# A change to a kernel

A Trainium2 kernel in raw Bass. Each change is traced through the code before it is run; then its result is given, and at the end why.

## The inputs

The reference program's inputs, by name, type and shape:

~~~text
x: float32 [8, 100, 256]
ctx_512: float32 [8, 1444, 64]
L0_xattn_Wq: float32 [256, 256]
L0_xattn_Wkv_expand: float32 [512, 64]
L0_xattn_Wout: float32 [256, 256]
L0_ffn_router_w: float32 [8, 256]
L0_ffn_gate_up_proj: float32 [8, 256, 1024]
L0_ffn_down_proj: float32 [8, 512, 256]
L0_ffn_shared_gate_w: float32 [256, 512]
L0_ffn_shared_up_w: float32 [256, 512]
L0_ffn_shared_down_w: float32 [512, 256]
L1_xattn_Wq: float32 [2048, 256]
L1_xattn_w_kc_q: float32 [16, 128, 192]
L1_xattn_w_kc_kv: float32 [16, 128, 64]
L1_xattn_W_qr: float32 [16, 192, 64]
L1_xattn_W_kr: float32 [16, 64, 64]
L1_xattn_Wo: float32 [256, 2048]
L1_ffn_w_gate: float32 [1024, 256]
L1_ffn_w_up: float32 [1024, 256]
L1_ffn_w_down: float32 [256, 1024]
L1_ffn_ln_weight: float32 [1024]
~~~

## The kernel

This version passes the check below. Parts that the changes do not touch are left out, as marked.

~~~python
from contextlib import ExitStack
import concourse.bass as bass
from concourse import mybir
F32 = mybir.dt.float32
F32R = mybir.dt.float32r
BF16 = mybir.dt.bfloat16
ALU = mybir.AluOpType
ACT = mybir.ActivationFunctionType
AX = mybir.AxisListType
B, S, D = 8, 100, 256
T = B * S
HT = T // 2
DC = D // 128
LC, CD = 1444, 64
NH, HD = 16, 16
HS = 32
HG = 4
NG = NH // HG
NE, FI = 8, 512
FM = FI // 128
QK, QB, RD = 128, 192, 64
KT = 12
KP = -(-LC // KT)
KL = LC - (KP - 1) * KT
GH = NH // 2
GQ = GH * S
MT = -(-NH * S // 128)
MN = 482
MSTART = (0, 481, 962)
F1 = 1024
FC = F1 // 128
SLOTS = NG * KT
LAG = 3
KEEP_AT, TURN_AT, SPREAD_AT = 3, 4, 5
X_SLOT = 0
KEY_SLOT = (8, 10, 12)
BIG_SLOT = (1, 4, 7, 10)
LAT_SLOT = (4, 7, 10, 12)
M_SLOT = (14, 18, 22, 24, 26, 28, 30, 32, 34, 36, 37, 39, 40)
MX_SLOT = 42
OUT_SLOT = 8
XQ_SLOT, GU_SLOT = 17, (19, 21)
SQ_SLOT, QH_SLOT = 22, (25, 27, 29, 31)
HQ_SLOT, DOWN_SLOT = 35, 38
X4_SLOT, H_NORM_SLOT = 10, 24
ROTATE_SLOT = (4, 5, 7, 8, 10, 11)
LN_EPS, RMS_EPS, Q_EPS, Q_MAX = 1e-5, 1e-6, 1e-5, 127.0
ROUND = 12582912.0
MASKED = -1e30
LO_ROW = 32
ITEMS = (NE + 1) * FM * 2
EBUF = 2
CHUNKS = (NE + 1) * FM
TERNARY_AFTER = (5, 7)
MEAN_ITEM = (14, 36, 53)
DOWN_LAG = 2
PT_BUF, PS_BUF = 3, 4
KV_BUF = 3
def key_rows(t):
    return KP if t < KL else KP - 1
def key_start(t):
    return t * KP if t <= KL else KL * KP + (t - KL) * (KP - 1)
def m_rows(i):
    return min(128, NH * S - 128 * i)
EARLY = 4
def max_bank(b, i):
    return 4 if b or (i > EARLY and i % 2) else 0
def groups_for(i):
    return (min(128 * (i + 1), NH * S) - 1) // HT + 1
def build(nc, x, ctx_in, wq0, wkv0, wout0, router, gate_up, down, sh_gate, sh_up, sh_down,
          wq1, kcq, kckv, wqr, wkr, wo1, fg, fu, fd, lnw, rope_q, rope_kc, rope_ks, out):
    with ExitStack() as ctx:
        def sem(name):
            return ctx.enter_context(nc.semaphore(name))
        total = 212544
        slab_at = -(-nc.sbuf_base // 64) * 64
        ctx.enter_context(nc.sbuf_tensor("slab", [128, total // 4 + 16], F32))
        cursor = [0]
        def size_of(shape, dt):
            n = 2 if dt == BF16 else 4
            for d in shape[1:]:
                n *= d
            return -(-n // 32) * 32
        def place(name, shape, dt=F32):
            at = cursor[0]
            cursor[0] += size_of(shape, dt)
            assert cursor[0] <= total, (name, cursor[0])
            return nc.alloc_sbuf_tensor_at(name, shape, dt, offset=slab_at + at)
# ... lines 89 to 112 left out
        eq = place("eq", [S, B, NE])
        cand = place("cand", [S, B, NE])
        score = place("score", [S, B, NE])
        order = place("order", [S, NE])
        mx0 = [place(f"mx0_{i}", [S, NH]) for i in range(2)]
        rec0 = place("rec0", [S, NH])
# ... lines 119 to 126 left out
        rstdh = place("rstdh", [S, 1])
        after_fixed = cursor[0]
        wkr_n = place("wkr_n", [CD, NH, RD])
        wqr_n = place("wqr_n", [QB // 2, 2 * NH, RD])
# ... lines 131 to 134 left out
        woT = [place(f"woT{i}", [QK, 2, D]) for i in range(2)]
        end_1 = cursor[0]
        cursor[0] = after_fixed
        wq1_n = place("wq1_n", [QK, NH, D])
        kcq_n = place("kcq_n", [QK, NH, QB])
        after_qb = cursor[0]
        fw = place("fw", [128, 2 * F1])
        fq = [place(f"fq{i}", [128, 2 * F1], BF16) for i in range(3)]
        end_2 = cursor[0]
        cursor[0] = after_fixed
        kv = [place(f"kv{i}", [KP, KT, 2 * CD + 1], F32R) for i in range(2)]
        craw = [place(f"craw{i}", [KP, KT, CD]) for i in range(2)]
        ropekc = place("ropekc", [KP, KT, CD])
        ropeks = place("ropeks", [KP, KT, CD])
        kcos = place("kcos", [KP, 2, CD])
        ksin = place("ksin", [KP, 2, CD])
        kraw = place("kraw", [KP, 2, CD])
        y = [place(f"y{i}", [S, D]) for i in range(2)]
        assert cursor[0] <= after_qb
        cursor[0] = after_qb
        kv += [place(f"kv{i}", [KP, KT, 2 * CD + 1], F32R) for i in range(2, KV_BUF)]
        ctu = place("ctu", [128, GQ])
        ct = place("ct", [128, GQ])
        lnw_b = place("lnw_b", [S, F1])
        sums = [place(f"sums{i}", [CD + 1, HT]) for i in range(2)]
        end_3 = cursor[0]
        after_stage = max(end_1, end_2, end_3)
        cursor[0] = after_stage
        xnT = place("xnT", [128, DC, T])
        xn = place("xn", [S, B, D])
        wqT = place("wqT", [128, DC, NG, 128])
        wkT = place("wkT", [CD, NG, 128])
        wvT = place("wvT", [CD, D])
        woutT = place("woutT", [128, DC, D])
        routerT = place("routerT", [128, DC, NE])
        ctx0T = place("ctx0T", [CD, T])
        qT = place("qT", [128, NG, T])
        kT = place("kT", [128, NG, T])
        vaug = place("vaug", [S, B, NH, HD + 1])
        sm = [place(f"sm{i}", [S, NH, S]) for i in range(2)]
        turned_once = cursor[0]
        wq_n = place("wq_n", [128, DC, D])
        wout_n = place("wout_n", [128, DC, D])
        router_n = place("router_n", [NE, D])
        cursor[0] = turned_once
        pT = place("pT", [S, NH, S])
        mask = place("mask", [S, S])
        turned_once = cursor[0]
        wkv_n = place("wkv_n", [128, 4, CD])
        ctx0 = place("ctx0", [S, B, CD])
        cursor[0] = turned_once
        oT = place("oT", [128, DC, S])
        ao = place("ao", [S, D])
        cursor[0] = after_stage + size_of([128, DC, T], F32)
        xh = place("xh", [128, DC, T], F32R)
        xl = place("xl", [128, DC, T], F32R)
        scB = place("scB", [128, NE, T])
        egu = [place(f"egu{i}", [128, DC, 2, FM, 128]) for i in range(EBUF)]
        edn = [place(f"edn{i}", [128, FM, D]) for i in range(EBUF)]
# ... lines 194 to 197 left out
        hf = place("hf", [128, HT])
        scT_at = cursor[0]
        hh = [place(f"hh{i}", [128, HT], F32R) for i in range(3)]
        hl = [place(f"hl{i}", [128, HT], F32R) for i in range(3)]
        cursor[0] = scT_at
        scT = place("scT", [128, T], F32R)
        cursor[0] = after_stage
        gs = [place(f"gs{i}", [128, HT]) for i in range(2)]
        sg = [place(f"sg{i}", [128, HT]) for i in range(2)]
        cursor[0] = after_stage + 3 * size_of([128, DC, T], F32)
        yT = place("yT", [128, DC, T])
        cursor[0] = after_stage
        khl = [place(f"khl{i}", [128, LC], F32R) for i in range(2)]
        kh1 = [place(f"kh1{i}", [CD + 1, LC], F32R) for i in range(2)]
# ... lines 212 to 230 left out
        ps = ctx.enter_context(nc.psum_tensor("ps", [128, 8, 512], F32))
# ... lines 232 to 245 left out
        qb_product, qb_kept_a, qb_kept_v = sem("qb_product"), sem("qb_kept_a"), sem("qb_kept_v")
        w_abs, w_mean, w_scaled, w_quant = sem("w_abs"), sem("w_mean"), sem("w_scaled"), sem("w_quant")
        fq_turned, fq_kept = sem("fq_turned"), sem("fq_kept")
        s0_done, s0_masked, s0_max, s0_shifted, s0_exp = (
            sem("s0_done"), sem("s0_masked"), sem("s0_max"), sem("s0_shifted"), sem("s0_exp"))
        p0_turned, p0_kept_a, p0_kept_v = sem("p0_turned"), sem("p0_kept_a"), sem("p0_kept_v")
        pv0_done, ao_ready, o0_turned, o0_kept, out0_done, x1_ready = (
            sem("pv0_done"), sem("ao_ready"), sem("o0_turned"), sem("o0_kept"), sem("out0_done"), sem("x1_ready"))
        var2_ready, rstd2_ready, xn2_ready, xn2_turned, xn2_kept = (
            sem("var2_ready"), sem("rstd2_ready"), sem("xn2_ready"), sem("xn2_turned"), sem("xn2_kept"))
        logits_done, top_ready, gate_ready, score_ready = (
            sem("logits_done"), sem("top_ready"), sem("gate_ready"), sem("score_ready"))
        sc_clear, sel_ready = sem("sc_clear"), sem("sel_ready")
        sc_turned, sc_kept, sc_spread, sc_spread_kept_a, sc_spread_kept_v = (
            sem("sc_turned"), sem("sc_kept"), sem("sc_spread"), sem("sc_spread_kept_a"), sem("sc_spread_kept_v"))
        xh_ready, xl_ready, wg_hi, wg_lo, wd_hi, wd_lo = (
            sem("xh_ready"), sem("xl_ready"), sem("wg_hi"), sem("wg_lo"), sem("wd_hi"), sem("wd_lo"))
        gu_done, gs_ready, silu_done, hf_ready, hh_ready, hl_ready, down_done = (
            sem("gu_done"), sem("gs_ready"), sem("silu_done"), sem("hf_ready"), sem("hh_ready"), sem("hl_ready"), sem("down_done"))
        y_kept_a, y_kept_v, y_turned, x2_ready = sem("y_kept_a"), sem("y_kept_v"), sem("y_turned"), sem("x2_ready")
        var3_ready, rstd3_ready, xn3_ready, x3_turned, x3_kept = (
            sem("var3_ready"), sem("rstd3_ready"), sem("xn3_ready"), sem("x3_turned"), sem("x3_kept"))
        kv_ready, k_turned, k_kept = (
            sem("kv_ready"), sem("k_turned"), sem("k_kept"))
        qbig_done, rope_done, q_done, q_hi, q_lo = (
            sem("qbig_done"), sem("rope_done"), sem("q_done"), sem("q_hi"), sem("q_lo"))
        m_done, m_reduced, max_ready, m_turned, m_kept = sem("m_done"), sem("m_reduced"), sem("max_ready"), sem("m_turned"), sem("m_kept")
        max_row = [sem(f"max_row{i}") for i in range(2)]
        s_done, ph_ready, pl_ready, pv_done = (
            sem("s_done"), sem("ph_ready"), sem("pl_ready"), sem("pv_done"))
        sums_kept, sums_turned, sums_inverted, c_kept, sum_spread, c_ready, o_done, x3_ready = (
            sem("sums_kept"), sem("sums_turned"), sem("sums_inverted"), sem("c_kept"), sem("sum_spread"), sem("c_ready"), sem("o_done"), sem("x3_ready"))
# ... lines 278 to 285 left out
        SET_UP = 7 + NE
        LG_AT = 400
        ST1 = 16
        block = ctx.enter_context(nc.Block())
        def load_expert(sp, e):
            g, d, s = egu[e % EBUF][:, :, :, :, :].rearrange("p c a m q -> p c a (m q)"), edn[e % EBUF], ld_e[e % EBUF]
            if e == 0:
                sp.dma_start(g[:, :, 0, :], sh_gate.rearrange("(c p) n -> p c n", p=128)).then_inc(s, 16)
                sp.dma_start(g[:, :, 1, :], sh_up.rearrange("(c p) n -> p c n", p=128)).then_inc(s, 16)
                sp.dma_start(d[:, :, :], sh_down.rearrange("(m p) n -> p m n", p=128)).then_inc(s, 16)
            else:
                sp.dma_start(egu[e % EBUF][:, :, :, :, :].rearrange("p c a m q -> p c (a m q)"),
                             gate_up[e - 1].rearrange("(c p) n -> p c n", p=128)).then_inc(s, 16)
                sp.dma_start(d[:, :, :], down[e - 1].rearrange("(m p) n -> p m n", p=128)).then_inc(s, 16)
        def load_ternary(sp, i):
            if i:
                sp.wait_ge(w_scaled, i)
            dst = fw[:, :].rearrange("p (r n) -> p r n", r=2 if i == 2 else FC)
            sp.dma_start(dst, (fg, fu, fd)[i].rearrange("(r p) n -> p r n", p=128)).then_inc(ld_f[i], 16)
        def expert_loaded(e):
            return 32 * (e // EBUF + 1) + (16 if e % EBUF == 0 else 0)
        def split_slot(k):
            i = k // 2 + (k % 2 == 0)
            return i if 2 <= i < CHUNKS else None
        def load_keys(sp, b):
            if b >= 2:
                sp.wait_ge(kv_ready, KT // 2 * (b - 1))
            c = craw[b % 2]
            sp.dma_start(c[0:KP - 1, :, :], ctx_in[b, 0:(KP - 1) * KT, :].rearrange("(p t) d -> p t d", t=KT)).then_inc(ld_craw[b % 2], 16)
            sp.dma_start(c[KP - 1:KP, 0:KL, :], ctx_in[b, (KP - 1) * KT:LC, :].rearrange("(p t) d -> p t d", t=KL)).then_inc(ld_craw[b % 2], 16)
        def store_y(sp, b):
            sp.wait_ge(y_ready, b + 1)
            sp.dma_start(out[b], y[b % 2][:, :]).then_inc(y_stored[b % 2], 16)
        @block.sync
        def _(sp):
# ... lines 321 to 348 left out
            for e in range(EBUF, NE + 1):
                sp.wait_ge(wg_lo, FM * (e - EBUF + 1))
                sp.wait_ge(wd_lo, FM * (e - EBUF + 1))
                load_expert(sp, e)
                if e in TERNARY_AFTER:
# ... lines 354 to 389 left out
        def norm_x4(pool, power, b):
            pool.wait_ge(var4_ready, b + 1)
            power(rstd4[:, :], veps4[:, :], S).then_inc(rstd4_ready, 1)
        def norm_h(pool, power, b):
            pool.wait_ge(varh_ready, b + 1)
            power(rstdh[:, :], vh[:, :], S).then_inc(rstdh_ready, 1)
        @block.gpsimd
        def _(pool):
            steps = [0]
            def step(ins):
                steps[0] += 1
                ins.then_inc(pool_step, 1)
                pool.wait_ge(pool_step, steps[0])
            def power(dst, src, rows):
                return nc.gpsimd.tensor_tensor(dst, src, mhalf[0:rows, 0:src.shape[1]], ALU.pow)
# ... lines 405 to 413 left out
            for e in range(NE):
                nc.gpsimd.memset(order[:, e:e + 1], float(NE - e)).then_inc(set_up, 1)
            step(nc.gpsimd.memset(mask[:, :], 0.0))
            nc.gpsimd.affine_select(out=mask[:, :], in_=mask[:, :], compare_op=ALU.is_ge, fill=MASKED,
# ... lines 418 to 421 left out
            for i in range(B + 2):
                if i < B:
                    pool.wait_ge(s0_max, i + 1)
                    nc.gpsimd.tensor_tensor(sm[i % 2][:, :, :], sm[i % 2][:, :, :],
                                            mx0[i % 2][:, :].unsqueeze(2).to_broadcast([S, NH, S]),
                                            ALU.subtract).then_inc(s0_shifted, 1)
                if i >= 2:
                    b = i - 2
                    pool.wait_ge(var2_ready, b + 1)
                    power(rstd[:, b:b + 1], veps[:, b:b + 1], S).then_inc(rstd2_ready, 1)
            pool.wait_ge(xn2_kept, B)
            pool.wait_ge(out0_done, B)
            nc.gpsimd.memset(scT[:, :].bitcast(F32), 0.0).then_inc(sc_clear, 1)
# ... lines 435 to 442 left out
            for i in range(3):
# ... lines 444 to 448 left out
                step(nc.gpsimd.tensor_scalar(fw[:, :], fw[:, :], -1.0, ROUND, ALU.max, ALU.add))
                nc.gpsimd.tensor_scalar(fq[i][:, :], fw[:, :], ROUND, None, ALU.subtract).then_inc(w_scaled, 1)
                pool.wait_ge(w_scaled, i + 1)
                pool.wait_ge(w_quant, 2 * i + 2)
# ... lines 453 to 461 left out
            for b in range(B):
                for s in range(SLOTS):
# ... lines 464 to 468 left out
                    nc.gpsimd.tensor_tensor(pl[k % PS_BUF][r, :], pt[k % PT_BUF][r, :], ph[k % PS_BUF][r, :].bitcast(F32),
                                            ALU.subtract).then_inc(pl_ready, 1)
                    if b and s == X4_SLOT:
                        pool.wait_ge(pl_ready, k + 1)
# ... lines 473 to 482 left out
        def _(pe):
            mm, turn = nc.tensor.matmul, nc.tensor.transpose
            def job_bank(n):
                if n >= 4:
                    pe.wait_ge(w_kept, n - 3)
                return ps[:, 4 + n % 4, :]
# ... lines 489 to 522 left out
            def proj_bank():
                if job >= 4:
                    pe.wait_ge(proj_kept_v if job % 2 else proj_kept_a, (job - 4) // 2 + 1)
                return ps[:, job % 4, :]
            for n in range(2):
                pe.wait_ge(w_kept, 8 + 2 * n)
                for g in range(NG):
# ... lines 530 to 534 left out
                    o = proj_bank()
                    mm(o[:, 0:HT], wkT[:, g, :], ctx0T[:, HT * n:HT * n + HT], start=True, stop=True).then_inc(proj_done, 1)
                    job += 1
            for b in range(B):
                o = proj_bank()
                mm(o[0:S, 0:D], ctx0T[:, S * b:S * b + S], wvT[:, :], start=True, stop=True).then_inc(proj_done, 1)
                job += 1
            pe.wait_ge(ld_st1, 32)
# ... lines 543 to 582 left out
            def logits(b):
                for c in range(DC):
                    last = mm(ps[0:S, 6, LG_AT + NE * b:LG_AT + NE * b + NE], xnT[:, c, S * b:S * b + S], routerT[:, c, :],
                              start=c == 0, stop=c == DC - 1)
                return last
            def qb_head(h):
                if h == 0:
                    pe.wait_ge(ld_st2, 32)
                for c in range(DC):
                    last = mm(ps[:, h % 4, QB * c:QB * c + QB], wq1_n[:, h, 128 * c:128 * c + 128], kcq_n[:, h, :],
                              start=True, stop=True)
                last.then_inc(qb_product, 1)
# ... lines 595 to 597 left out
            for step in range(B + 3):
# ... lines 599 to 611 left out
                if 1 <= step <= B:
                    b = step - 1
                    pe.wait_ge(s0_exp, b + 1)
                    for half in range(2):
# ... lines 616 to 619 left out
                        elif b:
                            pe.wait_ge(p0_kept_v, b)
                            if step >= 4:
                                pe.wait_ge(xn2_kept, step - 3)
                        for j in range(8):
                            last = turn(ps[0:S, 4 + j // 4, S * (j % 4):S * (j % 4) + S],
# ... lines 626 to 645 left out
                if step >= 3:
                    b = step - 3
                    pe.wait_ge(xn2_ready, b + 1)
                    if b:
                        pe.wait_ge(xn2_kept, b)
                    for c in range(DC):
                        last = turn(ps[:, 5, S * c:S * c + S], xn[:, b, 128 * c:128 * c + 128], ident[0:S, 0:S])
                    last.then_inc(xn2_turned, 1)
                if 2 <= step <= B + 1:
# ... lines 655 to 660 left out
                    last.then_inc(out0_done, 1)
            pe.wait_ge(xn2_kept, B)
            pe.wait_ge(ao_ready, B)
            for b in range(B - 3, B):
# ... lines 665 to 667 left out
            for b in range(B):
                last = turn(ps[0:NE, 4 + b // 4, S * (b % 4):S * (b % 4) + S], score[:, b, :], ident[0:S, 0:S])
            last.then_inc(sc_turned, 1)
            pe.wait_ge(sel_ready, 1)
            pe.wait_ge(sc_kept, 1)
            for e in range(NE):
                if e >= 2:
                    pe.wait_ge(sc_spread_kept_v if e % 2 else sc_spread_kept_a, e // 2)
                for n in range(2):
                    last = mm(ps[:, 4 + 2 * (e % 2) + n, 0:HT], sel[:, e:e + 1].to_broadcast([128, 128]),
                              scT[:, HT * n:HT * n + HT], start=True, stop=True)
                last.then_inc(sc_spread, 1)
            pe.wait_ge(sc_spread_kept_a, NE // 2)
            pe.wait_ge(sc_spread_kept_v, NE // 2)
            pe.wait_ge(qb_kept_a, NH // 2)
            pe.wait_ge(qb_kept_v, NH // 2)
            pe.wait_ge(xl_ready, 1)
            for k in range(ITEMS + DOWN_LAG):
                if k < ITEMS:
                    i, n = k // 2, k % 2
                    pe.wait_ge(wg_lo, i + 1)
                    if k >= 2:
                        pe.wait_ge(hf_ready, k - 1)
                    cols = slice(HT * n, HT * n + HT)
                    for a in range(2):
                        for c in range(DC):
                            hi, lo = wgh[i % 2][:, c, a, :], wgl[i % 2][:, c, a, :]
                            for p, (w, v) in enumerate(((hi, xh), (lo, xh), (hi, xl))):
                                last = mm(ps[:, 4 + 2 * a + n, 0:HT], w, v[:, c, cols],
                                          start=c == 0 and p == 0, stop=c == DC - 1 and p == 2)
                    last.then_inc(gu_done, 1)
                if k >= DOWN_LAG:
                    j = k - DOWN_LAG
                    i, n = j // 2, j % 2
                    pe.wait_ge(wd_lo, i + 1)
                    pe.wait_ge(hl_ready, j + 1)
                    for c in range(DC):
# ... lines 705 to 732 left out
            def turn_x3(b):
                pe.wait_ge(xn3_ready, b + 1)
                for c in range(DC):
                    last = turn(ps[:, 4, S * c:S * c + S], xn3[:, 128 * c:128 * c + 128], ident[0:S, 0:S])
                last.then_inc(x3_turned, 1)
# ... lines 738 to 765 left out
            def turn_keys(b, j):
                pe.wait_ge(kv_ready, KT // 2 * b + 2 * j + 2)
                if 3 * b + j:
                    pe.wait_ge(k_kept, 3 * b + j)
                if j == 0 and b >= 2:
                    pe.wait_ge(c_ready, NG * (b - 1))
                for t in range(4 * j, 4 * j + 4):
                    at = key_start(t) - key_start(4 * j)
                    last = turn(ps[:, 7, at:at + key_rows(t)], kv[b % KV_BUF][0:key_rows(t), t, 0:2 * CD].bitcast(F32),
                                ident[0:key_rows(t), 0:key_rows(t)])
                last.then_inc(k_turned, 1)
# ... lines 777 to 789 left out
            def turn_max(b):
                pe.wait_ge(tails_set, 2)
                pe.wait_ge(max_ready, b + 1)
                turn(ps[0:MT, 6, 0:128], nmx[b % 2][:, :], ident[:, :]).then_inc(m_turned, 1)
            def scores(k):
                b, c, t = k // SLOTS, k // KT % NG, k % KT
                if k % SLOTS == 0:
                    pe.wait_ge(max_row[b % 2], 32 * (b // 2 + 1))
                if k >= 2:
                    pe.wait_ge(ph_ready, k - 1)
                keys = slice(key_start(t), key_start(t) + key_rows(t))
                for lhs, rhs, first in ((khl[b % 2], qh[b % 2], True), (kh1[b % 2], ql[b % 2], False)):
                    last = mm(ps[0:key_rows(t), k % 2, 0:HT], lhs[:, keys], rhs[:, HT * c:HT * c + HT],
                              start=first, stop=not first)
                last.then_inc(s_done, 1)
            def values(k):
                b, t, q = k // SLOTS, k % KT, k // KT
                pe.wait_ge(ph_ready, k + 1)
                if t == 0 and q >= 2:
                    pe.wait_ge(c_kept, q - 1)
                r, bank = slice(0, key_rows(t)), ps[:, 2 + q % 2, 0:HT]
                w, hi, lo = kv[b % KV_BUF], ph[k % PS_BUF], pl[k % PS_BUF]
                mm(bank[0:CD + 1, :], w[r, t, CD:2 * CD + 1], hi[r, :], start=t == 0, stop=False)
                mm(bank[0:CD, :], w[r, t, 0:CD], hi[r, :], start=False, stop=False)
                pe.wait_ge(pl_ready, k + 1)
                mm(bank[0:CD + 1, :], w[r, t, CD:2 * CD + 1], lo[r, :], start=False, stop=t == KT - 1).then_inc(pv_done, 1)
            def turn_sums(q):
                pe.wait_ge(sums_kept, q + 1)
                if q:
                    pe.wait_ge(c_ready, q)
                if q % NG == 0 and q // NG + 1 < B:
                    pe.wait_ge(k_kept, 3 * (q // NG + 2))
                for i in range(HG):
                    last = mm(ps[0:S, 7, i:i + 1], sums[q % 2][CD:CD + 1, S * i:S * i + S], ones[CD:CD + 1, 0:1],
                              start=True, stop=True)
                last.then_inc(sums_turned, 1)
            def spread_sums(q):
                a = q % NG // 2
                pe.wait_ge(sums_inverted, q + 1)
                for i in range(HG):
                    last = mm(ps[CD * a:CD * a + CD, 7, S * i:S * i + S], inv[q % 2][:, i:i + 1].to_broadcast([S, CD]),
                              ident[0:S, 0:S], start=True, stop=True)
                last.then_inc(sum_spread, 1)
            def attention_out(b):
                pe.wait_ge(c_ready, NG * (b + 1))
                if b + 2 < B:
                    pe.wait_ge(q_lo, NG * (b + 2) + 2)
                for h in range(GH):
                    last = mm(ps[0:S, 6, 0:D], ct[:, S * h:S * h + S], bmat[:, h, :], start=h == 0, stop=h == GH - 1)
                last.then_inc(o_done, 1)
            def maxima_read(b, s):
                if b + 2 < B:
                    pe.wait_ge(m_reduced, 3 * (MT * (b + 2) + sum(x < s for x in M_SLOT)))
            def turn_xq(b):
                pe.wait_ge(xq_ready, b + 1)
                maxima_read(b, XQ_SLOT)
                o = ps[:, 4, :].bitcast(BF16)
                for c in range(DC):
                    last = turn(o[:, S * c:S * c + S], xq[:, 128 * c:128 * c + 128], ident_bf[0:S, 0:S])
                last.then_inc(xq_turned, 1)
# ... lines 850 to 865 left out
            def turn_hq(b):
                pe.wait_ge(hq_ready, b + 1)
                maxima_read(b, HQ_SLOT)
                o = ps[:, 4, :].bitcast(BF16)
                for f in range(FC):
                    last = turn(o[:, S * f:S * f + S], hq[:, 128 * f:128 * f + 128], ident_bf[0:S, 0:S])
                last.then_inc(hq_turned, 1)
            def ffn_down(b):
                pe.wait_ge(hq_kept, b + 1)
                maxima_read(b, DOWN_SLOT)
                for f in range(FC):
                    last = mm(ps[0:S, 5, 0:D], hqT[:, f, :], wdT[:, f, :], start=f == 0, stop=f == FC - 1)
                last.then_inc(down1_done, 1)
            def feed_forward_read(b, s):
                if s > XQ_SLOT:
                    pe.wait_ge(xq_kept, b + 1)
                if s > GU_SLOT[1]:
                    pe.wait_ge(h1_part, 2 * b + 2)
                if s > HQ_SLOT:
                    pe.wait_ge(hq_kept, b + 1)
                if s > DOWN_SLOT:
                    pe.wait_ge(y_ready, b + 1)
# ... lines 888 to 960 left out
        def _(act):
            def keep(dst, src, **more):
                return nc.scalar.activation(dst, src, ACT.Copy, **more)
# ... lines 964 to 1011 left out
            for step in range(B + 3):
# ... lines 1013 to 1019 left out
                    h = 2 * (step - 1)
                    act.wait_ge(qb_product, h + 1)
                    o = ps[:, h % 4, 0:DC * QB].rearrange("p (c q) -> p c q", c=DC)
                    keep(wqb[:, :, h, :], o[:, :, 0:128])
                    keep(wqt[:, :, h, :], o[:, :, 128:QB]).then_inc(qb_kept_a, 1)
                if step < B:
                    act.wait_ge(s0_shifted, step + 1)
                    nc.scalar.activation(sm[step % 2][:, :, :], sm[step % 2][:, :, :], ACT.Exp, scale=HD ** -0.5)\
                      .then_inc(s0_exp, 1)
                if 2 <= step <= B + 1:
                    act.wait_ge(o0_turned, step - 1)
                    keep(oT[:, :, :].rearrange("p c q -> p (c q)"), ps[:, 4, 0:DC * S]).then_inc(o0_kept, 1)
                if step >= 3:
                    b = step - 3
                    act.wait_ge(xn2_turned, b + 1)
                    keep(xnT[:, :, S * b:S * b + S], ps[:, 5, 0:DC * S].rearrange("p (c q) -> p c q", c=DC)).then_inc(xn2_kept, 1)
            act.wait_ge(top_ready, 1)
            nc.scalar.activation(gatev[:, :], top[:, :], ACT.Sigmoid).then_inc(gate_ready, 1)
            keep(xh[:, :, :], xnT[:, :, :]).then_inc(xh_ready, 1)
            def split_gate_up(i):
                e, m = i // FM, i % FM
                act.wait_ge(ld_e[e % EBUF], expert_loaded(e))
                if i >= 2:
                    act.wait_ge(gu_done, 2 * i - 2)
                keep(wgh[i % 2][:, :, :, :], egu[e % EBUF][:, :, :, m, :]).then_inc(wg_hi, 1)
            def split_down(i):
                e, m = i // FM, i % FM
                if i >= 2:
                    act.wait_ge(down_done, 2 * i - 2)
                keep(wdh[i % 2][:, :], edn[e % EBUF][:, m, :]).then_inc(wd_hi, 1)
            for i in range(2):
                split_gate_up(i)
                split_down(i)
            for e in range(0, NE, 2):
                act.wait_ge(sc_spread, e + 1)
                keep(scB[:, e, :].rearrange("p (n q) -> p n q", n=2), ps[:, 4:6, 0:HT]).then_inc(sc_spread_kept_a, 1)
            for k in range(ITEMS):
                i = split_slot(k)
                if i is not None:
                    (split_down if k % 2 else split_gate_up)(i)
                if k < 2 * FM:
                    act.wait_ge(gu_done, k + 1)
                    src = ps[:, 4 + k % 2, 0:HT]
                else:
                    act.wait_ge(gs_ready, k + 1 - 2 * FM)
                    src = gs[k % 2][:, :]
                nc.scalar.activation(sg[k % 2][:, :], src, ACT.Silu).then_inc(silu_done, 1)
                act.wait_ge(hf_ready, k + 1)
                if k >= 3:
                    act.wait_ge(down_done, k - 2)
                keep(hh[k % 3][:, :], hf[:, :]).then_inc(hh_ready, 1)
# ... lines 1071 to 1082 left out
            def keep_x3(b):
                act.wait_ge(x3_turned, b + 1)
                keep(x3T[:, :, :].rearrange("p c q -> p (c q)"), ps[:, 4, 0:DC * S]).then_inc(x3_kept, 1)
            def keep_q(b, g):
                k = NG * b + g
                act.wait_ge(q_done, k + 1)
                if g == 0 and b >= 2:
                    act.wait_ge(s_done, SLOTS * (b - 1))
                for p in (0, CD):
                    last = nc.scalar.activation(qh[b % 2][p:p + CD, HT * g:HT * g + HT], ps[0:CD, 6, 0:HT], ACT.Copy)
                last.then_inc(q_hi, 1)
            def keep_keys(b, j):
                act.wait_ge(k_turned, 3 * b + j + 1)
                if j == 0 and b >= 2:
                    act.wait_ge(s_done, SLOTS * (b - 1))
                k0 = key_start(4 * j)
                n = key_start(4 * j + 4) - k0
                keep(khl[b % 2][:, k0:k0 + n], ps[:, 7, 0:n])
                keep(kh1[b % 2][0:CD, k0:k0 + n], ps[CD:128, 7, 0:n]).then_inc(k_kept, 1)
            def keep_max(b):
                act.wait_ge(m_turned, b + 1)
                if b >= 2:
                    act.wait_ge(max_row[b % 2], 32 * (b // 2))
                nc.scalar.activation(nmr[b % 2][:, :], ps[0:MT, 6, 0:128], ACT.Copy).then_inc(m_kept, 1)
            def keep_context(q):
                act.wait_ge(pv_done, KT * (q + 1))
                if q >= 2:
                    act.wait_ge(sums_turned, q - 1)
                if q >= NG:
                    act.wait_ge(c_ready, q - NG + 1)
                keep(sums[q % 2][CD:CD + 1, :], ps[CD:CD + 1, 2 + q % 2, 0:HT]).then_inc(sums_kept, 1)
                a = q % NG // 2
                keep(ctu[CD * a:CD * a + CD, HT * (q % 2):HT * (q % 2) + HT], ps[0:CD, 2 + q % 2, 0:HT]).then_inc(c_kept, 1)
            def keep_xq(b):
                act.wait_ge(xq_turned, b + 1)
                o = ps[:, 4, :].bitcast(BF16)
                keep(xqT[:, :, :].rearrange("p c q -> p (c q)"), o[:, 0:DC * S]).then_inc(xq_kept, 1)
            def silu_gate(b):
                act.wait_ge(g_done, b + 1)
                if b:
                    act.wait_ge(hq_ready, b)
                nc.scalar.activation(sg1[:, :].rearrange("p (n q) -> p n q", n=2), ps[0:S, 5:7, :], ACT.Silu,
                                     scale=qsc[:, 2:3]).then_inc(silu1_done, 1)
            def square_h(b):
                act.wait_ge(h1_part, 2 * b + 2)
                nc.scalar.activation(sg1[:, :], h1[:, :], ACT.Square, accum_out=ssq[:, 0:1]).then_inc(h1_square, 1)
            def turn_hq(b):
                act.wait_ge(hq_turned, b + 1)
                o = ps[:, 4, :].bitcast(BF16)
                keep(hqT[:, :, :].rearrange("p f q -> p (f q)"), o[:, 0:FC * S]).then_inc(hq_kept, 1)
# ... lines 1133 to 1177 left out
        def _(dve):
            steps = [0]
            tt, ts, stt = nc.vector.tensor_tensor, nc.vector.tensor_scalar, nc.vector.scalar_tensor_tensor
            def step(ins):
                steps[0] += 1
                ins.then_inc(dve_step, 1)
                dve.wait_ge(dve_step, steps[0])
# ... lines 1185 to 1194 left out
            for b in range(B):
                ts(xn[:, b, :], x_sb[:, b, :], mv[:, b, 0:1], rstd[:, b:b + 1], ALU.subtract, ALU.mult).then_inc(xn_ready, 1)
            for job in range(1, 24, 2):
                dve.wait_ge(proj_done, job + 1)
# ... lines 1199 to 1212 left out
            dve.wait_ge(set_up, SET_UP)
            tt(sel[:, :], ident[:, 0:NE], ident[:, LO_ROW:LO_ROW + NE], ALU.add).then_inc(sel_ready, 1)
            for s in range(B + 3):
                if s < B:
# ... lines 1217 to 1219 left out
                    m = sm[s % 2]
                    tt(m[:, :, :].rearrange("p (i g) k -> p i g k", i=HG),
                       ps[0:S, 0:HG, 0:HT].rearrange("p i (g k) -> p i g k", g=NG),
                       mask[:, :].unsqueeze(1).unsqueeze(1).to_broadcast([S, HG, NG, S]), ALU.add).then_inc(s0_masked, 1)
                    dve.wait_ge(s0_masked, s + 1)
                    nc.vector.tensor_reduce(mx0[s % 2][:, :], m[:, :, :], AX.X, ALU.max).then_inc(s0_max, 1)
                if 1 <= s <= B:
                    b = s - 1
# ... lines 1228 to 1239 left out
                        dve.wait_ge(o0_turned, b)
                    o = ps[0:S, 6, 0:NH * (HD + 1)].rearrange("p (h d) -> p h d", d=HD + 1)
                    step(nc.vector.reciprocal(rec0[:, :], o[:, :, HD]))
                    tt(ao[:, :].rearrange("p (h d) -> p h d", d=HD), o[:, :, 0:HD],
                       rec0[:, :].unsqueeze(2).to_broadcast([S, NH, HD]), ALU.mult).then_inc(ao_ready, 1)
                if 2 <= s <= B + 1:
                    b = s - 2
                    dve.wait_ge(out0_done, b + 1)
                    tt(x_sb[:, b, :], x_sb[:, b, :], ps[0:S, 7, 0:D], ALU.add).then_inc(x1_ready, 1)
                    dve.wait_ge(x1_ready, b + 1)
                    step(nc.vector.bn_stats(stats[:, b, :], x_sb[:, b, :]))
                    step(nc.vector.bn_aggr(mv[:, b, :], stats[:, b, :]))
                    ts(veps[:, b:b + 1], mv[:, b, 1:2], LN_EPS, None, ALU.add).then_inc(var2_ready, 1)
                    dve.wait_ge(rstd2_ready, b + 1)
                    ts(xn[:, b, :], x_sb[:, b, :], mv[:, b, 0:1], rstd[:, b:b + 1], ALU.subtract, ALU.mult).then_inc(xn2_ready, 1)
            dve.wait_ge(logits_done, 1)
            lg = ps[0:S, 6, LG_AT:LG_AT + B * NE].rearrange("p (b e) -> p b e", e=NE)
            def over(v):
                return v.unsqueeze(2).to_broadcast([S, B, NE])
            nc.vector.tensor_reduce(top[:, :], lg, AX.X, ALU.max).then_inc(top_ready, 1)
            dve.wait_ge(top_ready, 1)
            step(tt(eq[:, :, :], lg, over(top[:, :]), ALU.is_equal))
            step(tt(cand[:, :, :], eq[:, :, :], order[:, :].unsqueeze(1).to_broadcast([S, B, NE]), ALU.mult))
            step(nc.vector.tensor_reduce(pick[:, :], cand[:, :, :], AX.X, ALU.max))
            step(tt(eq[:, :, :], cand[:, :, :], over(pick[:, :]), ALU.is_equal))
            dve.wait_ge(gate_ready, 1)
            tt(score[:, :, :], eq[:, :, :], over(gatev[:, :]), ALU.mult).then_inc(score_ready, 1)
            dve.wait_ge(sc_clear, 1)
            dve.wait_ge(sc_turned, 1)
            turned = ps[0:NE, 4:6, 0:HT]
            hi, lo = scT[0:NE, :], scT[LO_ROW:LO_ROW + NE, :]
            step(nc.vector.tensor_copy(hi.rearrange("p (n q) -> p n q", n=2), turned))
            tt(lo.rearrange("p (n q) -> p n q", n=2), turned, hi.bitcast(F32).rearrange("p (n q) -> p n q", n=2),
               ALU.subtract).then_inc(sc_kept, 1)
            dve.wait_ge(xh_ready, 1)
            tt(xl[:, :, :], xnT[:, :, :], xh[:, :, :].bitcast(F32), ALU.subtract).then_inc(xl_ready, 1)
            def split_gate_up(i):
                e, m = i // FM, i % FM
                dve.wait_ge(wg_hi, i + 1)
                tt(wgl[i % 2][:, :, :, :], egu[e % EBUF][:, :, :, m, :], wgh[i % 2][:, :, :, :].bitcast(F32),
                   ALU.subtract).then_inc(wg_lo, 1)
            def split_down(i):
                e, m = i // FM, i % FM
                dve.wait_ge(wd_hi, i + 1)
                tt(wdl[i % 2][:, :], edn[e % EBUF][:, m, :], wdh[i % 2][:, :].bitcast(F32), ALU.subtract).then_inc(wd_lo, 1)
            def weight_mean(i):
                dve.wait_ge(ld_f[i], 16)
                nc.vector.tensor_reduce(wcol[:, i:i + 1], fw[:, :], AX.X, ALU.add, apply_absolute_value=True)\
                  .then_inc(w_abs, 1)
                dve.wait_ge(w_mean, i + 1)
                step(ts(wmean[:, i:i + 1], wsum[:, i:i + 1], 1.0 / (F1 * D), Q_EPS, ALU.mult, ALU.max))
                nc.vector.reciprocal(winv[:, i:i + 1], wmean[:, i:i + 1]).then_inc(w_quant, 2)
            for i in range(2):
                split_gate_up(i)
                split_down(i)
            for e in range(1, NE, 2):
                dve.wait_ge(sc_spread, e + 1)
                nc.vector.tensor_copy(scB[:, e, :].rearrange("p (n q) -> p n q", n=2), ps[:, 6:8, 0:HT])\
                  .then_inc(sc_spread_kept_v, 1)
            for k in range(ITEMS):
                e, n = k // (2 * FM), k % 2
                if k in MEAN_ITEM:
                    weight_mean(MEAN_ITEM.index(k))
                if e == 0:
                    up = ps[:, 6 + n, 0:HT]
                else:
                    sc, up = scB[:, e - 1, HT * n:HT * n + HT], hf[:, :]
                    dve.wait_ge(gu_done, k + 1)
                    tt(gs[n][:, :], ps[:, 4 + n, 0:HT], sc, ALU.mult).then_inc(gs_ready, 1)
                    dve.wait_ge(hl_ready, k)
                    step(tt(hf[:, :], ps[:, 6 + n, 0:HT], sc, ALU.mult))
                dve.wait_ge(silu_done, k + 1)
                if k and e == 0:
                    dve.wait_ge(hl_ready, k)
                tt(hf[:, :], sg[n][:, :], up, ALU.mult).then_inc(hf_ready, 1)
                i = split_slot(k)
                if i is not None:
                    (split_down if k % 2 else split_gate_up)(i)
                dve.wait_ge(hh_ready, k + 1)
                tt(hl[k % 3][:, :], hf[:, :], hh[k % 3][:, :].bitcast(F32), ALU.subtract).then_inc(hl_ready, 1)
            for n in range(2):
                dve.wait_ge(down_done, ITEMS - 1 + n)
                nc.vector.tensor_copy(yT[:, 1, HT * n:HT * n + HT], ps[:, 2 + n, 0:HT]).then_inc(y_kept_v, 1)
            for b in range(B):
                dve.wait_ge(y_turned, b + 1)
                tt(x_sb[:, b, :], x_sb[:, b, :], ps[0:S, 4 + b % 4, 0:D], ALU.add).then_inc(x2_ready, 1)
                dve.wait_ge(x2_ready, b + 1)
                last = nc.vector.bn_stats(stats[:, b, :], x_sb[:, b, :])
# ... lines 1328 to 1333 left out
            def norm_x3(b):
                if b:
                    dve.wait_ge(x3_turned, b)
                ts(xn3[:, :], x_sb[:, b, :], mv[:, b, 0:1], rstd[:, b:b + 1], ALU.subtract, ALU.mult).then_inc(xn3_ready, 1)
            def rope(b, g):
                k = NG * b + g
# ... lines 1340 to 1343 left out
                for j in range(2):
                    tt(o[:, j, :, :], ps[:, 4, 0:HT].rearrange("p (i q) -> p i q", i=HG),
                       ropeq[:, j, :].unsqueeze(1).to_broadcast([128, HG, S]), ALU.mult)
                for j in range(2):
                    for a in range(2):
                        last = tt(o[CD * j:CD * j + CD, 2, a:HG:2, :],
                                  ps[CD * a:CD * a + CD, 5, 0:HT // 2].rearrange("p (i q) -> p i q", i=HG // 2),
                                  ropeq[CD * a:CD * a + CD, 2 + j, :].unsqueeze(1).to_broadcast([CD, HG // 2, S]), ALU.mult)
                last.then_inc(rope_done, 1)
            def low_q(b, g):
                k = NG * b + g
                cols = slice(HT * g, HT * g + HT)
                dve.wait_ge(q_hi, k + 1)
                tt(ql[b % 2][0:CD, cols], ps[0:CD, 6, 0:HT], qh[b % 2][0:CD, cols].bitcast(F32), ALU.subtract).then_inc(q_lo, 1)
            def reduce_max(b, i):
                w = m_rows(i)
                if i == 0 and b:
                    dve.wait_ge(max_ready, b)
                for n in range(3):
                    dve.wait_ge(m_done, 3 * (MT * b + i) + n + 1)
                    nc.vector.tensor_reduce(nm3[0:w, i, n:n + 1], ps[0:w, max_bank(b, i) + n, 0:MN], AX.X, ALU.max)\
                      .then_inc(m_reduced, 1)
            def join_max(b):
                dve.wait_ge(m_reduced, 3 * MT * (b + 1))
                if b >= 2:
                    dve.wait_ge(m_turned, b - 1)
                nc.vector.tensor_reduce(nmx[b % 2][:, :], nm3[:, :, :], AX.X, ALU.max, negate=True).then_inc(max_ready, 1)
            def invert_sums(q):
                dve.wait_ge(sums_turned, q + 1)
                if q >= 2:
                    dve.wait_ge(sum_spread, q - 1)
                nc.vector.reciprocal(inv[q % 2][:, :], ps[0:S, 7, 0:HG]).then_inc(sums_inverted, 1)
            def divide(q):
                dve.wait_ge(sum_spread, q + 1)
                dve.wait_ge(c_kept, q + 1)
                if q >= NG and q % NG == 0:
                    dve.wait_ge(o_done, q // NG)
                a = q % NG // 2
                p, cols = slice(CD * a, CD * a + CD), slice(HT * (q % 2), HT * (q % 2) + HT)
                tt(ct[p, cols], ctu[p, cols], ps[p, 7, 0:HT], ALU.mult).then_inc(c_ready, 1)
            def residual(b):
                dve.wait_ge(o_done, b + 1)
                tt(x_sb[:, b, :], x_sb[:, b, :], ps[0:S, 6, 0:D], ALU.add).then_inc(x3_ready, 1)
                dve.wait_ge(x3_ready, b + 1)
                step(nc.vector.bn_stats(stats4[:, :], x_sb[:, b, :]))
                step(nc.vector.bn_aggr(mv4[:, :], stats4[:, :]))
                ts(veps4[:, :], mv4[:, 1:2], LN_EPS, None, ALU.add).then_inc(var4_ready, 1)
            def quantise_x(b):
# ... lines 1392 to 1402 left out
                ts(qsc[:, 3:4], qsc[:, 4:5], 1.0 / Q_MAX, wmean[0:S, 1:2], ALU.mult, ALU.mult)
                ts(xq[:, :], xn4[:, :], ROUND, Q_MAX, ALU.subtract, ALU.min).then_inc(xq_ready, 1)
            def hidden(b, half):
                dve.wait_ge(silu1_done, b + 1)
                dve.wait_ge(u_done, 2 * b + half + 1)
                cols = slice(512 * half, 512 * half + 512)
                stt(h1[:, cols], ps[0:S, 4, :], qsc[:, 3:4], sg1[:, cols], ALU.mult, ALU.mult).then_inc(h1_part, 1)
            def hidden_norm(b):
                dve.wait_ge(h1_square, b + 1)
                ts(vh[:, :], ssq[:, 0:1], 1.0 / F1, RMS_EPS, ALU.mult, ALU.add).then_inc(varh_ready, 1)
            def quantise_h(b, part):
# ... lines 1414 to 1424 left out
                else:
                    if b:
                        dve.wait_ge(hq_turned, b)
                    ts(hq[:, :], h1[:, :], ROUND, Q_MAX, ALU.subtract, ALU.min).then_inc(hq_ready, 1)
            def result(b):
                dve.wait_ge(down1_done, b + 1)
                if b >= 2:
                    dve.wait_ge(y_stored[b % 2], 16 * (b // 2))
                stt(y[b % 2][:, :], ps[0:S, 5, 0:D], qsc[:, 0:1], x_sb[:, b, :], ALU.mult, ALU.add).then_inc(y_ready, 1)
# ... lines 1434 to 1493 left out
def rope_tables():
    import numpy as np
    def table(length, dim):
        inv = (np.float32(1.0) / np.power(np.float32(10000.0), np.arange(0, dim, 2, dtype=np.float32) / np.float32(dim))).astype(np.float32)
        f = np.arange(length, dtype=np.float32)[:, None] * inv[None, :]
        return np.repeat(np.sin(f), 2, axis=-1), np.repeat(np.cos(f), 2, axis=-1)
# ... lines 1500 to 1505 left out
    rope_q[:, 2] = np.tile(cos_q[:, 128:QB].T, (2, 1))
    rope_q[:, 3] = np.tile(turned[:, 128:QB].T, (2, 1))
# ... lines 1508 to 1510 left out
_INS = ['x', 'ctx_512', 'L0_xattn_Wq', 'L0_xattn_Wkv_expand', 'L0_xattn_Wout', 'L0_ffn_router_w',
# ... lines 1512 to 1514 left out
def kernel(**inputs):
# ... lines 1516 to 1522 left out
    for name in _INS + list(tables):
        a = _np.ascontiguousarray(tables[name] if name in tables else inputs[name])
        arrays[f"in_{name}_dram"] = a
        args.append(nc.dram_tensor(f"in_{name}_dram", a.shape, _mybir.dt.from_np(a.dtype), kind="ExternalInput").ap())
    args.append(nc.dram_tensor("out_0_dram", (B, S, D), F32, kind="ExternalOutput").ap())
# ... lines 1528 to 1531 left out
~~~

## The check

Each version is built for the chip and then run in the instruction-level simulator with its race detector on. The run must end, and the outputs must be finite and agree with the reference within bounds. A version can fail by a data race, a semaphore race, a deadlock, NaN or inf, wrong values, a read of memory that it has not written, or a refusal by the build. The simulator fills memory that was never written with NaN and refuses most reads of bytes that still belong to an earlier tile.

## Change 1, to the kernel above

~~~diff
--- before.py
+++ after.py
@@ -161,13 +161,14 @@
         after_stage = max(end_1, end_2, end_3)
         cursor[0] = after_stage
         xnT = place("xnT", [128, DC, T])
-        xn = place("xn", [S, B, D])
         wqT = place("wqT", [128, DC, NG, 128])
         wkT = place("wkT", [CD, NG, 128])
         wvT = place("wvT", [CD, D])
         woutT = place("woutT", [128, DC, D])
         routerT = place("routerT", [128, DC, NE])
         ctx0T = place("ctx0T", [CD, T])
+        cursor[0] = max(cursor[0], after_stage + 3 * size_of([128, DC, T], F32))
+        xn = place("xn", [S, B, D])
         qT = place("qT", [128, NG, T])
         kT = place("kT", [128, NG, T])
         vaug = place("vaug", [S, B, NH, HD + 1])
@@ -258,8 +259,8 @@
         sc_clear, sel_ready = sem("sc_clear"), sem("sel_ready")
         sc_turned, sc_kept, sc_spread, sc_spread_kept_a, sc_spread_kept_v = (
             sem("sc_turned"), sem("sc_kept"), sem("sc_spread"), sem("sc_spread_kept_a"), sem("sc_spread_kept_v"))
-        xh_ready, xl_ready, wg_hi, wg_lo, wd_hi, wd_lo = (
-            sem("xh_ready"), sem("xl_ready"), sem("wg_hi"), sem("wg_lo"), sem("wd_hi"), sem("wd_lo"))
+        xl_ready, wg_hi, wg_lo, wd_hi, wd_lo = (
+            sem("xl_ready"), sem("wg_hi"), sem("wg_lo"), sem("wd_hi"), sem("wd_lo"))
         gu_done, gs_ready, silu_done, hf_ready, hh_ready, hl_ready, down_done = (
             sem("gu_done"), sem("gs_ready"), sem("silu_done"), sem("hf_ready"), sem("hh_ready"), sem("hl_ready"), sem("down_done"))
         y_kept_a, y_kept_v, y_turned, x2_ready = sem("y_kept_a"), sem("y_kept_v"), sem("y_turned"), sem("x2_ready")
@@ -681,7 +682,7 @@
             pe.wait_ge(sc_spread_kept_v, NE // 2)
             pe.wait_ge(qb_kept_a, NH // 2)
             pe.wait_ge(qb_kept_v, NH // 2)
-            pe.wait_ge(xl_ready, 1)
+            pe.wait_ge(xl_ready, B)
             for k in range(ITEMS + DOWN_LAG):
                 if k < ITEMS:
                     i, n = k // 2, k % 2
@@ -1032,10 +1033,11 @@
                 if step >= 3:
                     b = step - 3
                     act.wait_ge(xn2_turned, b + 1)
-                    keep(xnT[:, :, S * b:S * b + S], ps[:, 5, 0:DC * S].rearrange("p (c q) -> p c q", c=DC)).then_inc(xn2_kept, 1)
+                    o = ps[:, 5, 0:DC * S].rearrange("p (c q) -> p c q", c=DC)
+                    keep(xnT[:, :, S * b:S * b + S], o)
+                    keep(xh[:, :, S * b:S * b + S], o).then_inc(xn2_kept, 1)
             act.wait_ge(top_ready, 1)
             nc.scalar.activation(gatev[:, :], top[:, :], ACT.Sigmoid).then_inc(gate_ready, 1)
-            keep(xh[:, :, :], xnT[:, :, :]).then_inc(xh_ready, 1)
             def split_gate_up(i):
                 e, m = i // FM, i % FM
                 act.wait_ge(ld_e[e % EBUF], expert_loaded(e))
@@ -1047,12 +1049,12 @@
                 if i >= 2:
                     act.wait_ge(down_done, 2 * i - 2)
                 keep(wdh[i % 2][:, :], edn[e % EBUF][:, m, :]).then_inc(wd_hi, 1)
+            for e in range(0, NE, 2):
+                act.wait_ge(sc_spread, e + 1)
+                keep(scB[:, e, :].rearrange("p (n q) -> p n q", n=2), ps[:, 4:6, 0:HT]).then_inc(sc_spread_kept_a, 1)
             for i in range(2):
                 split_gate_up(i)
                 split_down(i)
-            for e in range(0, NE, 2):
-                act.wait_ge(sc_spread, e + 1)
-                keep(scB[:, e, :].rearrange("p (n q) -> p n q", n=2), ps[:, 4:6, 0:HT]).then_inc(sc_spread_kept_a, 1)
             for k in range(ITEMS):
                 i = split_slot(k)
                 if i is not None:
@@ -1252,6 +1254,11 @@
                     ts(veps[:, b:b + 1], mv[:, b, 1:2], LN_EPS, None, ALU.add).then_inc(var2_ready, 1)
                     dve.wait_ge(rstd2_ready, b + 1)
                     ts(xn[:, b, :], x_sb[:, b, :], mv[:, b, 0:1], rstd[:, b:b + 1], ALU.subtract, ALU.mult).then_inc(xn2_ready, 1)
+                if s >= 3:
+                    b = s - 3
+                    dve.wait_ge(xn2_kept, b + 1)
+                    own = slice(S * b, S * b + S)
+                    tt(xl[:, :, own], xnT[:, :, own], xh[:, :, own].bitcast(F32), ALU.subtract).then_inc(xl_ready, 1)
             dve.wait_ge(logits_done, 1)
             lg = ps[0:S, 6, LG_AT:LG_AT + B * NE].rearrange("p (b e) -> p b e", e=NE)
             def over(v):
@@ -1271,8 +1278,6 @@
             step(nc.vector.tensor_copy(hi.rearrange("p (n q) -> p n q", n=2), turned))
             tt(lo.rearrange("p (n q) -> p n q", n=2), turned, hi.bitcast(F32).rearrange("p (n q) -> p n q", n=2),
                ALU.subtract).then_inc(sc_kept, 1)
-            dve.wait_ge(xh_ready, 1)
-            tt(xl[:, :, :], xnT[:, :, :], xh[:, :, :].bitcast(F32), ALU.subtract).then_inc(xl_ready, 1)
             def split_gate_up(i):
                 e, m = i // FM, i % FM
                 dve.wait_ge(wg_hi, i + 1)
@@ -1289,13 +1294,13 @@
                 dve.wait_ge(w_mean, i + 1)
                 step(ts(wmean[:, i:i + 1], wsum[:, i:i + 1], 1.0 / (F1 * D), Q_EPS, ALU.mult, ALU.max))
                 nc.vector.reciprocal(winv[:, i:i + 1], wmean[:, i:i + 1]).then_inc(w_quant, 2)
-            for i in range(2):
-                split_gate_up(i)
-                split_down(i)
             for e in range(1, NE, 2):
                 dve.wait_ge(sc_spread, e + 1)
                 nc.vector.tensor_copy(scB[:, e, :].rearrange("p (n q) -> p n q", n=2), ps[:, 6:8, 0:HT])\
                   .then_inc(sc_spread_kept_v, 1)
+            for i in range(2):
+                split_gate_up(i)
+                split_down(i)
             for k in range(ITEMS):
                 e, n = k // (2 * FM), k % 2
                 if k in MEAN_ITEM:
~~~

### Trace

1. The diff, hunk by hunk.
 - Placement: `xn` moves from just behind `xnT` to behind `ctx0T`, with the cursor raised to at least `after_stage + 3 * size_of(...)`. `wqT`, `wkT`, `wvT`, `woutT`, `routerT`, `ctx0T` move down; `qT` and what follows move a little.
 - Semaphores: `xh_ready` is dropped.
 - Tensor engine: `xl_ready` is awaited at `B` = 8 instead of 1.
 - Activation: `xh` is now kept per batch from bank 5 at steps 3 to 10, and `xn2_kept` rides on that second copy. The whole-tensor `xh` copy goes.
 - Activation: the `scB` loop goes ahead of the first two splits.
 - Vector: a new block at `s >= 3` writes `xl` for batch `s - 3`; the late whole `xl` and its `xh_ready` wait go.
 - Vector: the `scB` loop goes ahead of the first splits.

2. New addresses, in bytes per partition from `after_stage`. `xnT` is 2·800·4 = 6400, at 0..6400. `wqT` is 4096, at 6400..10496. `wkT` is 2048, to 12544. `wvT` is 1024, to 13568. `woutT` is 2·256·4 = 2048, at 13568..15616. `routerT` is 64, at 15616..15680. `ctx0T` is 3200, to 18880. The cursor is raised to 19200, and `xn` takes 19200..27392. `qT` begins at 27392; it was at 27072, so the shift is 320 bytes. The end of the region depends on left-out placements, so no total is formed.

3. The overlay. `cursor[0] = after_stage + size_of([128, DC, T], F32)` puts `xh` at 6400..12800 and `xl` at 12800..19200. `scB` begins at 19200. So `xh` covers `wqT`, `wkT` and the first 256 bytes of `wvT`; `xl` covers the rest of `wvT`, all of `woutT`, all of `routerT` and `ctx0T`.

4. Does the early `xh` write hurt a live reader? `wqT`, `wkT` and `wvT` serve the projections, whose jobs on the tensor engine precede `for step in range(B + 3)`. The first `xh` write waits for `xn2_turned` 1, issued at step 3 by that same engine, whose matmuls complete in program order according to the Trainium skill. That closes `xh`. `ctx0T` closes likewise, since its printed readers are in the projection loops.

5. Are `woutT` and `routerT` dead when `xl` begins? `routerT` is read by `logits(b)`: `routerT[:, c, :]`. For the last three batches the loop `for b in range(B - 3, B):` follows the step loop, after `pe.wait_ge(xn2_kept, B)` and `pe.wait_ge(ao_ready, B)`; its body is left out, but it is where the last batches' logits belong, since `logits(7)` needs `xnT` of batch 7, kept only at `xn2_kept` 8, and `logits_done` is awaited by the vector engine right after its step loop. `woutT` is the turned output weight of the first attention; the matmuls ending in `out0_done` at steps 2 to 9 are left out in part, yet no other turned weight of that layer has the role.

6. Which bytes does each `xl` trip write? Batch b, chunk 0 writes 12800 + 400b to 13200 + 400b; chunk 1 writes 3200 higher.
 - b = 0 (s = 3): 12800..13200 and 16000..16400, in `wvT` and `ctx0T`. No harm.
 - b = 1 (s = 4): 13200..13600, including the first 32 bytes of `woutT`.
 - b = 5 (s = 8): 14800..15200, inside `woutT`.
 - b = 7 (s = 10): 15600..16000, including the end of `woutT` and all 64 bytes of `routerT`.

7. Is the b = 7 write ordered after `logits(7)`? The vector engine's last trip has `dve.wait_ge(xn2_kept, 8)` and then the `tt` into `xl`. Its wait for `logits_done` comes only after the loop. The tensor engine also waits for `xn2_kept` 8, then `ao_ready` 8, long met. Both engines are released by the same increment and then touch `routerT`: one reads, one writes. No increment from the reader is awaited by the writer, nor the reverse: `xl_ready` is awaited only before the expert items. Nothing orders them. The logits of batch 7 cannot run earlier, because their left operand is written by the copy in front of that increment.

8. And `woutT`? At s = 8 the vector engine passes `out0_done` 7, produces `xn2_ready` 7, waits for `xn2_kept` 6 and writes `xl` batch 5. The tensor engine at step 9 has no softmax turn (`1 <= step <= B` fails), waits for `xn2_ready` 7 and `xn2_kept` 6, and then issues the output product for batch 7, whose `ao` was made earlier in s = 8. Again the write and the read follow the same signals with no edge between them, as far as the printed lines show. Also, batch 1's write at s = 4 spoils eight columns of `woutT`, while output products for batches 3 to 7 are still to come. Nothing reloads it, so the values would be wrong too.

9. Could the old order have been protecting this? The removed `xl` line stood after `sc_kept`, hence after `logits_done` and `out0_done` 8; the old `xh` copy stood after `top_ready`, also behind `logits_done`. The removal dropped `dve.wait_ge(xh_ready, 1)` and, with the move, these implied waits too. The placement hunk saves `xn` from the overlay, but not the two weights.

10. Remaining places. `xl` for batch b reads `xnT` and `xh` after `xn2_kept` b+1, which is attached to the second copy; the Trainium skill gives ScalarE a strict FIFO, and the first copy precedes the signalling one. `xh` is written and read with F32R and `bitcast(F32)` as before. Bank 5 is read twice before the increment, and the next turn waits on `xn2_kept`.

11. `scB` at 19200 now lies over `xn` and `qT`. Its first write follows `sc_spread`, which follows `score_ready` and all the turns of `xn`; that order holds through the tensor engine's queue. The reordered `scB` loops need only `sc_spread`, and the tensor engine's spread loop needs `sc_spread_kept_*` but no split, so no cycle forms. `xl_ready` counts to 8 with eight increments from one engine.

12. Weighing: the `routerT` conflict at batch 7 is unordered on every schedule, and the `woutT` conflict at batch 5 is likewise. Wrong attention outputs from the spoiled `woutT` are also certain but show only in the final comparison, whereas the race detector works during the run. The forecast is a data race on SBUF between the vector engine's `xl` writes and the tensor engine's weight reads.

Verdict before the run: it fails with a data race (chance of passing: 4 in 100).

### Result

The version read memory that it had not written, or went out of bounds.

~~~text
RuntimeError: Attempt to read data for sbuf tensor woutT_125 (id: 83) accessed memory that's potentially conflicting with
  - xl_144 (line 88, 
~~~

## Trying a fix

Step 8 found this fault, from step 6's addresses. The message, cut after `(line 88, `, names it: a read of `woutT_125` (id 83) meets bytes now owned by `xl_144`. A repair must keep `woutT`, and step 7's `routerT`, outside `xl` while the per-batch writes stay early.

~~~diff
--- before.py
+++ after.py
@@ -165,8 +165,8 @@
         wkT = place("wkT", [CD, NG, 128])
         wvT = place("wvT", [CD, D])
+        ctx0T = place("ctx0T", [CD, T])
+        cursor[0] = max(cursor[0], after_stage + 3 * size_of([128, DC, T], F32))
         woutT = place("woutT", [128, DC, D])
         routerT = place("routerT", [128, DC, NE])
-        ctx0T = place("ctx0T", [CD, T])
-        cursor[0] = max(cursor[0], after_stage + 3 * size_of([128, DC, T], F32))
         xn = place("xn", [S, B, D])
         qT = place("qT", [128, NG, T])
~~~

Both weights now start at 19200, past `xl`, under `scB`, whose first write follows their readers through `sc_spread`. Everything from `xn` to `ao` moves up by 2112 bytes. The layout then ends near 86496, likely below the expert layout's end, so space should hold. Expert buffers now lie over `kT`, `vaug` and `sm` differently; the left-out waits likely cover the last value products already. A hidden overlay remains the main risk. Chance of passing: 80 in 100.

The patched version passed the check.

The run confirms that moving both weights out of `xl` cures the fault; the patched version was not run on a chip. It keeps every per-batch write, at the price of moving `xn` to `ao` up. The forecast's "Both weights now start at 19200" is wrong for `routerT`, at 21248; its left-out expert waits were a guess. Another repair, not tried, would write `xl` after `logits_done`, which gives up the early per-batch writes.

## Why change 1 failed

The deciding rule is the stated check, which refuses most reads of bytes owned by another tile. Batch 4's product follows batch 1's write, since it needs the `ao` that the vector engine makes at s = 5, after that write; the tensor engine's own wait for that `ao` is in left-out lines. Before the change `woutT` lay at 21760..23808, beyond `xl`, whose write also stood after `sc_kept`. A chip would be harmed: `woutT` is overwritten and nothing printed reloads it.

The trace in hindsight. Step 8 reached the cause, but step 12 misranked it, saying the spoiled weights "show only in the final comparison, whereas the race detector works during the run". That was assumed; the check's own text says the simulator refuses most such reads. Step 12 also put batch 5 and batch 7 forward, though batch 1 comes first by the trip order, and the products from batch 4 on read after that write, so no race is needed.

Step 9 misleads where it says that the placement hunk saves `xn` "but not the two weights": before the change neither weight lay under `xl`, and it is this hunk that puts them there.

The second fault, `routerT` at batch 7, follows from the addresses, with its reader likely in the left-out body of the last logits loop. No run showed it, and the patched version lacks it.

To carry over. When a write into an overlay is moved earlier, or older buffers are placed anew under it, intersect its byte range, trip by trip, with each older buffer and list the reads still to come. Most certain later reads of the overwritten bytes are refused as foreign data, before the outputs are compared.
